# Layer 1 of the MLP issued and handed over per 128-column output block, with a new step order around it and a new split of the last group's pair moves

A Trainium2 kernel in raw Bass, reviewed for correctness before it was run.

## The reference

~~~python
import numpy as np
import jax
import jax.numpy as jnp
def _softmax(x, axis=-1):
    return jax.nn.softmax(x, axis=axis)
def _gelu(x):
    return jax.nn.gelu(x, approximate=True)
def _silu(x):
    return jax.nn.silu(x)
def _sigmoid(x):
    return jax.nn.sigmoid(x)
def _layernorm(x, axis=-1, eps=1e-05):
    m = jnp.mean(x, axis=axis, keepdims=True)
    v = jnp.var(x, axis=axis, keepdims=True)
    return (x - m) / jnp.sqrt(v + eps)
def _scatter_add(tgt, idx, src, axis=0):
    return tgt.at[idx].add(src)
def _segment_sum(src, seg, n):
    return jax.ops.segment_sum(src, seg, n)
kernel_name = 'mk_dlrm_tower_d1_rec_r8_b0b5d6'
def setup_inputs(seed: int=0):
    np.random.seed(seed)
    _w = jnp.asarray
    def _rec_inputs():
        import jax
        import jax.numpy as jnp
        _tk = jax.random.key(seed)
        dense_ctx = jax.random.normal(jax.random.fold_in(_tk, 190), (2048, 16), jnp.float32)
        ids = jnp.stack([jax.random.randint(jax.random.fold_in(_tk, 200 + f), (2048,), 0, v, jnp.int32) for f, v in enumerate([1250, 125000, 12500, 1000, 1250, 1000, 1250, 1250, 1250, 1250, 12500, 1250, 1250, 1250, 12500, 12500, 12500, 1000, 12500, 12500, 1250, 1000, 12500, 1250, 1000, 1250, 1250])], axis=1)
        tbl_0 = 0.05 * jax.random.normal(jax.random.fold_in(_tk, 500 + 0), (1250, 128), jnp.float32)
        tbl_1 = 0.05 * jax.random.normal(jax.random.fold_in(_tk, 500 + 1), (125000, 128), jnp.float32)
        tbl_2 = 0.05 * jax.random.normal(jax.random.fold_in(_tk, 500 + 2), (12500, 128), jnp.float32)
        tbl_3 = 0.05 * jax.random.normal(jax.random.fold_in(_tk, 500 + 3), (1000, 128), jnp.float32)
        tbl_4 = 0.05 * jax.random.normal(jax.random.fold_in(_tk, 500 + 4), (1250, 128), jnp.float32)
        tbl_5 = 0.05 * jax.random.normal(jax.random.fold_in(_tk, 500 + 5), (1000, 128), jnp.float32)
        tbl_6 = 0.05 * jax.random.normal(jax.random.fold_in(_tk, 500 + 6), (1250, 128), jnp.float32)
        tbl_7 = 0.05 * jax.random.normal(jax.random.fold_in(_tk, 500 + 7), (1250, 128), jnp.float32)
        tbl_8 = 0.05 * jax.random.normal(jax.random.fold_in(_tk, 500 + 8), (1250, 128), jnp.float32)
        tbl_9 = 0.05 * jax.random.normal(jax.random.fold_in(_tk, 500 + 9), (1250, 128), jnp.float32)
        tbl_10 = 0.05 * jax.random.normal(jax.random.fold_in(_tk, 500 + 10), (12500, 128), jnp.float32)
        tbl_11 = 0.05 * jax.random.normal(jax.random.fold_in(_tk, 500 + 11), (1250, 128), jnp.float32)
        tbl_12 = 0.05 * jax.random.normal(jax.random.fold_in(_tk, 500 + 12), (1250, 128), jnp.float32)
        tbl_13 = 0.05 * jax.random.normal(jax.random.fold_in(_tk, 500 + 13), (1250, 128), jnp.float32)
        tbl_14 = 0.05 * jax.random.normal(jax.random.fold_in(_tk, 500 + 14), (12500, 128), jnp.float32)
        tbl_15 = 0.05 * jax.random.normal(jax.random.fold_in(_tk, 500 + 15), (12500, 128), jnp.float32)
        tbl_16 = 0.05 * jax.random.normal(jax.random.fold_in(_tk, 500 + 16), (12500, 128), jnp.float32)
        tbl_17 = 0.05 * jax.random.normal(jax.random.fold_in(_tk, 500 + 17), (1000, 128), jnp.float32)
        tbl_18 = 0.05 * jax.random.normal(jax.random.fold_in(_tk, 500 + 18), (12500, 128), jnp.float32)
        tbl_19 = 0.05 * jax.random.normal(jax.random.fold_in(_tk, 500 + 19), (12500, 128), jnp.float32)
        tbl_20 = 0.05 * jax.random.normal(jax.random.fold_in(_tk, 500 + 20), (1250, 128), jnp.float32)
        tbl_21 = 0.05 * jax.random.normal(jax.random.fold_in(_tk, 500 + 21), (1000, 128), jnp.float32)
        tbl_22 = 0.05 * jax.random.normal(jax.random.fold_in(_tk, 500 + 22), (12500, 128), jnp.float32)
        tbl_23 = 0.05 * jax.random.normal(jax.random.fold_in(_tk, 500 + 23), (1250, 128), jnp.float32)
        tbl_24 = 0.05 * jax.random.normal(jax.random.fold_in(_tk, 500 + 24), (1000, 128), jnp.float32)
        tbl_25 = 0.05 * jax.random.normal(jax.random.fold_in(_tk, 500 + 25), (1250, 128), jnp.float32)
        tbl_26 = 0.05 * jax.random.normal(jax.random.fold_in(_tk, 500 + 26), (1250, 128), jnp.float32)
        _rk = jax.random.fold_in(_tk, 7)
        W_top1 = 0.0521996 * jax.random.normal(jax.random.fold_in(_tk, 801), (367, 512), jnp.float32)
        W_top2 = 0.0441942 * jax.random.normal(jax.random.fold_in(_tk, 802), (512, 256), jnp.float32)
        W_top3 = 0.0625 * jax.random.normal(jax.random.fold_in(_tk, 803), (256, 1), jnp.float32)
        b_top1 = jnp.zeros((512,), jnp.float32)
        b_top2 = jnp.zeros((256,), jnp.float32)
        return (dense_ctx, ids, tbl_0, tbl_1, tbl_2, tbl_3, tbl_4, tbl_5, tbl_6, tbl_7, tbl_8, tbl_9, tbl_10, tbl_11, tbl_12, tbl_13, tbl_14, tbl_15, tbl_16, tbl_17, tbl_18, tbl_19, tbl_20, tbl_21, tbl_22, tbl_23, tbl_24, tbl_25, tbl_26, W_top1, b_top1, W_top2, b_top2, W_top3)
    dense_ctx, ids, tbl_0, tbl_1, tbl_2, tbl_3, tbl_4, tbl_5, tbl_6, tbl_7, tbl_8, tbl_9, tbl_10, tbl_11, tbl_12, tbl_13, tbl_14, tbl_15, tbl_16, tbl_17, tbl_18, tbl_19, tbl_20, tbl_21, tbl_22, tbl_23, tbl_24, tbl_25, tbl_26, W_top1, b_top1, W_top2, b_top2, W_top3 = _rec_inputs()
    def _L0_rec_setup():
        import jax, jax.numpy as jnp
        import numpy as np
        B, F, D = (2048, 27, 128)
        _TRIL_I, _TRIL_J = np.tril_indices(F, k=-1)
        key = jax.random.key(seed)
        features = jax.random.normal(key, (B, F, D), dtype=jnp.float32)
        return {'features': features}
    _L0_rec_all = _L0_rec_setup()
    _L0_rec_in = {k: v for k, v in _L0_rec_all.items() if k in ()}
    del _L0_rec_all
    return {'dense_ctx': dense_ctx, 'ids': ids, 'tbl_0': tbl_0, 'tbl_1': tbl_1, 'tbl_2': tbl_2, 'tbl_3': tbl_3, 'tbl_4': tbl_4, 'tbl_5': tbl_5, 'tbl_6': tbl_6, 'tbl_7': tbl_7, 'tbl_8': tbl_8, 'tbl_9': tbl_9, 'tbl_10': tbl_10, 'tbl_11': tbl_11, 'tbl_12': tbl_12, 'tbl_13': tbl_13, 'tbl_14': tbl_14, 'tbl_15': tbl_15, 'tbl_16': tbl_16, 'tbl_17': tbl_17, 'tbl_18': tbl_18, 'tbl_19': tbl_19, 'tbl_20': tbl_20, 'tbl_21': tbl_21, 'tbl_22': tbl_22, 'tbl_23': tbl_23, 'tbl_24': tbl_24, 'tbl_25': tbl_25, 'tbl_26': tbl_26, 'W_top1': W_top1, 'b_top1': b_top1, 'W_top2': W_top2, 'b_top2': b_top2, 'W_top3': W_top3}
def reference(dense_ctx, ids, tbl_0, tbl_1, tbl_2, tbl_3, tbl_4, tbl_5, tbl_6, tbl_7, tbl_8, tbl_9, tbl_10, tbl_11, tbl_12, tbl_13, tbl_14, tbl_15, tbl_16, tbl_17, tbl_18, tbl_19, tbl_20, tbl_21, tbl_22, tbl_23, tbl_24, tbl_25, tbl_26, W_top1, b_top1, W_top2, b_top2, W_top3):
    import jax
    import jax.numpy as jnp
    def _L0_rec_ref(features):
        import jax, jax.numpy as jnp
        import numpy as np
        B, F, D = (2048, 27, 128)
        _TRIL_I, _TRIL_J = np.tril_indices(F, k=-1)
        xactions = jnp.einsum('bfd,bgd->bfg', features, features)
        activations = xactions[:, _TRIL_I, _TRIL_J]
        return activations
    e = jnp.stack([tbl_0[ids[:, 0]], tbl_1[ids[:, 1]], tbl_2[ids[:, 2]], tbl_3[ids[:, 3]], tbl_4[ids[:, 4]], tbl_5[ids[:, 5]], tbl_6[ids[:, 6]], tbl_7[ids[:, 7]], tbl_8[ids[:, 8]], tbl_9[ids[:, 9]], tbl_10[ids[:, 10]], tbl_11[ids[:, 11]], tbl_12[ids[:, 12]], tbl_13[ids[:, 13]], tbl_14[ids[:, 14]], tbl_15[ids[:, 15]], tbl_16[ids[:, 16]], tbl_17[ids[:, 17]], tbl_18[ids[:, 18]], tbl_19[ids[:, 19]], tbl_20[ids[:, 20]], tbl_21[ids[:, 21]], tbl_22[ids[:, 22]], tbl_23[ids[:, 23]], tbl_24[ids[:, 24]], tbl_25[ids[:, 25]], tbl_26[ids[:, 26]]], axis=1)
    z = _L0_rec_ref(e)
    z = z.reshape(z.shape[0], -1)
    h = jnp.concatenate([z, dense_ctx], axis=1)
    h = jnp.maximum(h @ W_top1 + b_top1, 0.0)
    h = jnp.maximum(h @ W_top2 + b_top2, 0.0)
    y = h @ W_top3
    return y
_drawn_inputs = setup_inputs
def setup_inputs(seed=0):
    import zlib
    import numpy as np
    out = dict(_drawn_inputs(seed))
    spreads = {'b_top1': (0.0, 0.1), 'b_top2': (0.0, 0.1)}
    factors = {}
    for name, (base, spread) in spreads.items():
        noise = np.random.default_rng([zlib.crc32(name.encode()), seed]).standard_normal(out[name].shape)
        drawn = base * np.exp(spread * noise) if base else spread * noise
        out[name] = jnp.asarray(drawn.astype(out[name].dtype))
    for name, factor in factors.items():
        out[name] = (out[name] * factor).astype(out[name].dtype)
    return out
~~~

## The kernel before

This version passed the check below.

~~~python
from contextlib import ExitStack
import numpy as np
import concourse.bass as bass
from concourse import mybir
F32 = mybir.dt.float32
F32R = mybir.dt.float32r
I32 = mybir.dt.int32
U32 = mybir.dt.uint32
ALU = mybir.AluOpType
ACT = mybir.ActivationFunctionType
P = 128
BATCH = 2048
FEATURES = 27
DIM = 128
DENSE = 16
VOCAB = [1250, 125000, 12500, 1000, 1250, 1000, 1250, 1250, 1250, 1250, 12500, 1250, 1250, 1250,
         12500, 12500, 12500, 1000, 12500, 12500, 1250, 1000, 12500, 1250, 1000, 1250, 1250]
HIDDEN1, HIDDEN2 = 512, 256
N_HOT = [10, 11, 11, 10, 11, 11, 11, 11]
MOST_HOT, LEAST_HOT = max(N_HOT), min(N_HOT)
HOT = sorted(range(FEATURES), key=lambda f: (VOCAB[f], f))[:MOST_HOT]
COLD = [f for f in range(FEATURES) if f not in HOT] + HOT[LEAST_HOT:]
ORDER = COLD + HOT[:LEAST_HOT]
MOST_COLD = FEATURES - LEAST_HOT
CHUNKS_OF = [-(-VOCAB[f] // P) for f in HOT]
CHUNK_AT = [sum(CHUNKS_OF[:k]) for k in range(MOST_HOT)]
ALL_CHUNKS = sum(CHUNKS_OF)
MAX_CHUNKS = max(CHUNKS_OF)
WIDTHS = sorted(set(CHUNKS_OF))
TILES = BATCH // P
GROUP_TILES = 2
COLS = GROUP_TILES * P
GROUPS = TILES // GROUP_TILES
LAST = GROUPS - 1
STRIPS = 4
STRIP = P // STRIPS
PAIR_COLS = FEATURES - 1
BANK_ROWS = 16
PAIR_BANKS = COLS // (STRIPS * BANK_ROWS)
TILE_BANKS = PAIR_BANKS // GROUP_TILES
FILL_RING = 4
IDS_RING = 6
ONE_HOT_RING = 20
RAW_SLOTS = 4
def hot_fills(g):
    return [(k, min(2, N_HOT[g] - k)) for k in range(0, N_HOT[g], 2)]
def cold_fills(g):
    n = FEATURES - N_HOT[g]
    return [(c, min(4, n - c)) for c in range(0, n, 4)]
def order():
    steps = []
    for g in range(GROUPS):
        hot = [("hot", g, j) for j in range(len(hot_fills(g)))]
        cold = [[("cold", g, t, j) for j in range(len(cold_fills(g)))] for t in range(GROUP_TILES)]
        b = g - 1
        if g == 0:
            steps += hot[:3] + cold[0] + hot[3:] + [("pairs", g, 0)]
            first_cold = cold[1]
            continue
        if b == 0:
            steps += [hot[0]] + first_cold[:2] + [("pairs", b, 1), first_cold[2], hot[1]] + first_cold[3:]
            steps += [("pairs", b, 2), ("pairs", b, 3)]
        else:
            steps += [hot[0], ("layer3", b - 1), ("pairs", b, 2), hot[1], ("pairs", b, 3)]
        steps += [hot[2]] + cold[0][:2] + [hot[3]] + cold[0][2:4] + hot[4:] + cold[0][4:]
        if g < LAST:
            steps += [("layer1", b, 0), ("layer1", b, 1), ("pairs", g, 0)] + cold[1][:2] + [("layer2", b, 0)]
            steps += [("pairs", g, 1)] + cold[1][2:] + [("layer2", b, 1)]
        else:
            steps += cold[1] + [("pairs", g, 0), ("pairs", g, 1), ("layer1", b, 0), ("pairs", g, 2), ("pairs", g, 3)]
            steps += [("layer1", b, 1), ("layer2", b, 0), ("layer2", b, 1)]
    return steps
STEPS = order()
def numbered(*kinds):
    return {step: n for n, step in enumerate(s for s in STEPS if s[0] in kinds)}
FILL = numbered("hot", "cold")
HOT_FILL = numbered("hot")
COLD_FILL = numbered("cold")
BANK = numbered("pairs")
WAITING = [step for step in FILL if step[0] == "hot" and step[1] == 1 and step[2] < 2]
NEXT_HOT = {a: b for a, b in zip(list(HOT_FILL), list(HOT_FILL)[1:])}
def is_early(step):
    return step[0] == "hot" and step[1] > 0 and step[2] < 2
def emptying():
    found, early = [], []
    for step in STEPS:
        if is_early(step):
            early.append(step)
        elif step in FILL:
            found.append(step)
        elif step[0] == "pairs" and step[2] == PAIR_BANKS - 1:
            found, early = found + early, []
    return {step: n for n, step in enumerate(found)}
EMPTIED = emptying()
RING = [step for step in FILL if step not in WAITING]
def ring_place(step):
    return RING.index(step)
def strips_of(engine, g, bank):
    if g == LAST:
        shares = {"dve": (3, 1, 2, 2), "act": (1, 3, 2, 2)}
    else:
        shares = {"dve": (2, 2, 0, 2), "act": (2, 2, STRIPS, 2)}
    n = shares[engine][bank]
    return tuple(range(n) if engine == "dve" else range(STRIPS - n, STRIPS))
def moved_through(engine, number):
    return sum(1 for _, g, bank in list(BANK)[:max(number, 0)] if strips_of(engine, g, bank))
def halves(k):
    n = CHUNKS_OF[k]
    return (0, n // 2), (n // 2, n)
def one_hot_parts():
    found, chunk = {}, 0
    for step in HOT_FILL:
        k0, n = hot_fills(step[1])[step[2]]
        for k in range(k0, k0 + n):
            for half, (c0, c1) in enumerate(halves(k)):
                found[step, k, half] = len(found), chunk
                chunk += c1 - c0
    return found
PARTS = one_hot_parts()
PART_ENDS = [first + halves(k)[half][1] - halves(k)[half][0] for (_, k, half), (_, first) in PARTS.items()]
def runs_of(step):
    k0, n = hot_fills(step[1])[step[2]]
    widths = CHUNKS_OF[k0:k0 + n]
    return [(w, widths.index(w), widths.index(w) + widths.count(w)) for w in sorted(set(widths))]
def localised_through(n):
    return sum(len(runs_of(step)) for step in list(HOT_FILL)[:n + 1])
def parts_through(step):
    return max(number for (s, _, _), (number, _) in PARTS.items() if s == step) + 1
def parts_in_the_way(end):
    return sum(1 for last in ([0] + PART_ENDS)[:-1] if last < end - ONE_HOT_RING)
PAIRS = FEATURES * (FEATURES - 1) // 2
CHUNKS = -(-(PAIRS + DENSE) // P)
HIGH = FEATURES - STRIPS * CHUNKS
LOW_SLOTS = -(-(HIGH - 1) // STRIPS)
SLOTS = LOW_SLOTS + CHUNKS
K2 = HIDDEN1 // P
M2 = HIDDEN2 // P
Z_MOVES = HIGH
def place(i):
    strip = (i - 1) % STRIPS
    return strip, SLOTS - len(range(strip, PAIR_COLS, STRIPS)) + (i - 1) // STRIPS
def homes():
    filled = {i: i for i in range(HIGH, FEATURES)}
    found = {}
    def put(name, n, high):
        strip, slot = place(high)
        found[name] = strip, slot - LOW_SLOTS, filled[high]
        filled[high] += n
    put(0, DENSE, STRIP - DENSE)
    for low in reversed(range(1, HIGH)):
        put(low, low, min(filled, key=lambda i: (filled[i], i)))
    assert all(PAIR_COLS <= n <= STRIP for n in filled.values())
    return found
HOMES = homes()
ALL_LOWS = list(range(1, HIGH)) + [0]
def lows_by(engine, t):
    movers = (("sp", "pool"), ("pool", "sp"))[t]
    return [low for n, low in enumerate(ALL_LOWS) if movers[n % len(movers)] == engine]
def contraction_rows():
    def pair(i, j):
        hi, lo = max(ORDER[i], ORDER[j]), min(ORDER[i], ORDER[j])
        return hi * (hi - 1) // 2 + lo
    rows = [None] * (CHUNKS * P)
    for i in range(1, FEATURES):
        if i < HIGH:
            strip, chunk, first = HOMES[i]
        else:
            strip, chunk, first = place(i)[0], place(i)[1] - LOW_SLOTS, 0
        at = chunk * P + STRIP * strip + first
        rows[at:at + i] = [pair(i, j) for j in range(i)]
    strip, chunk, first = HOMES[0]
    at = chunk * P + STRIP * strip + first
    rows[at:at + DENSE] = range(PAIRS, PAIRS + DENSE)
    return rows
def wait_count(engine, semaphore, count):
    if count > 0:
        engine.wait_ge(semaphore, count)
def build(nc, ids, ids_hot, tables, dense, w1, w2, vectors_dram, out):
    with ExitStack() as ctx:
        def sb(name, shape, dtype=F32):
            return ctx.enter_context(nc.sbuf_tensor(name, shape, dtype))
        def sem(name):
            return ctx.enter_context(nc.semaphore(name))
        ids_sb = sb("ids_sb", [P, TILES * FEATURES], I32)
        rows = sb("rows", [P, GROUP_TILES, MOST_COLD, DIM])
        hot_ids = sb("hot_ids", [P, IDS_RING, 2 * COLS], I32)
        table_hi = sb("table_hi", [P, ALL_CHUNKS, DIM], F32R)
        table_lo = sb("table_lo", [P, ALL_CHUNKS, DIM], F32R)
        one_hot = sb("one_hot", [P, ONE_HOT_RING, COLS], F32R)
        first_row_int = sb("first_row_int", [P, len(WIDTHS)], I32)
        first_row = sb("first_row", [P, len(WIDTHS)])
        ident = sb("ident", [P, P])
        et = sb("et", [P, COLS, FEATURES])
        w1_sb = sb("w1_sb", [P, CHUNKS, HIDDEN1])
        w2_sb = sb("w2_sb", [P, K2, HIDDEN2])
        vectors = sb("vectors", [P, K2 + 2 * M2])
        b1_sb, b2_sb, w3_sb = vectors[:, 0:K2], vectors[:, K2:K2 + M2], vectors[:, K2 + M2:K2 + 2 * M2]
        y_row = sb("y_row", [1, COLS])
        work = sb("work", [P, max(SLOTS + K2 + M2, (RAW_SLOTS - 1) * MAX_CHUNKS * DIM // COLS), COLS])
        spent_ids = hot_ids[:, :, :].rearrange("p s (h c) -> p (s h) c", c=COLS).bitcast(F32)
        homes_of_pairs = [work[:, 0:SLOTS, :]] * LAST + [spent_ids[:, 0:SLOTS, :]]
        zt = [home[:, LOW_SLOTS:SLOTS, :] for home in homes_of_pairs]
        low_cols = [home[:, 0:LOW_SLOTS, :] for home in homes_of_pairs]
        h1, h2 = work[:, SLOTS:SLOTS + K2, :], work[:, SLOTS + K2:SLOTS + K2 + M2, :]
        work_flat = work[:, :, :].rearrange("p a b -> p (a b)")
        raw = [work_flat[:, s * MAX_CHUNKS * DIM:(s + 1) * MAX_CHUNKS * DIM] for s in range(RAW_SLOTS - 1)]
        raw.append(w1_sb[:, :, :].rearrange("p a b -> p (a b)"))
        fill_ps = [ctx.enter_context(nc.psum_tensor(f"fill_ps{i}", [P, 512], F32)) for i in range(FILL_RING)]
        pair_ps = [ctx.enter_context(nc.psum_tensor(f"pair_ps{i}", [P, 512], F32)) for i in range(2)]
        mlp_ps = [ctx.enter_context(nc.psum_tensor(f"mlp_ps{i}", [P, 512], F32)) for i in range(2)]
        y_ps = [mlp_ps[0][STRIP * t:STRIP * t + 1, COLS:COLS + P] for t in range(GROUP_TILES)]
        y_last_ps = [pair_ps[t][0:1, 0:P] for t in range(GROUP_TILES)]
        first_ids_in = sem("first_ids_in")
        ids_in = sem("ids_in")
        rows_in = [[sem(f"rows_in{t}_{j}") for j in range(-(-MOST_COLD // 4))] for t in range(GROUP_TILES)]
        hot_ids_in = [sem(f"hot_ids_in{s}") for s in range(IDS_RING)]
        raw_in = [sem(f"raw_in{s}") for s in range(RAW_SLOTS)]
        hi_made = sem("hi_made")
        lo_made = sem("lo_made")
        hot_made = sem("hot_made")
        hot_used = sem("hot_used")
        consts = sem("consts")
        ident_ok = sem("ident_ok")
        first_row_ok = sem("first_row_ok")
        hot_ids_local = sem("hot_ids_local")
        cold_full = sem("cold_full")
        fill_moved = sem("fill_moved")
        pair_full = sem("pair_full")
        pair_moved_v = sem("pair_moved_v")
        pair_moved_a = sem("pair_moved_a")
        zt_clear = sem("zt_clear")
        z_in = sem("z_in")
        z_last_in = [sem(f"z_last_in{t}") for t in range(GROUP_TILES)]
        z_last_by_pool = [sem(f"z_last_by_pool{t}") for t in range(GROUP_TILES)]
        w_in = sem("w_in")
        h1_full = sem("h1_full")
        h1_done = sem("h1_done")
        h2_full = sem("h2_full")
        h2_done = sem("h2_done")
        y_full = sem("y_full")
        y_done = sem("y_done")
        stored = sem("stored")
        N_W = CHUNKS + 3
        block = ctx.enter_context(nc.Block())
        def wait_moved(engine, number):
            wait_count(engine, pair_moved_v, moved_through("dve", number))
            wait_count(engine, pair_moved_a, moved_through("act", number))
        def complete_zt(engine, g, c0, c1, lows, landed):
            wait_moved(engine, BANK["pairs", g, c1 // (COLS // PAIR_BANKS) - 1] + 1)
            for low in lows:
                strip, chunk, first = HOMES[low]
                row = STRIP * strip + first
                if low == 0:
                    engine.dma_start(zt[g][row:row + DENSE, chunk, c0:c1],
                                     dense[:, g * COLS + c0:g * COLS + c1]).then_inc(landed, 16)
                else:
                    from_row, slot = STRIP * place(low)[0], place(low)[1]
                    engine.dma_start(zt[g][row:row + low, chunk, c0:c1],
                                     low_cols[g][from_row:from_row + low, slot, c0:c1]).then_inc(landed, 16)
        def gathered(g, t, j):
            return 16 * sum(cold_fills(i)[j][1] for i in range(g + 1) if j < len(cold_fills(i)))
        def fill_psum(step):
            return mlp_ps[WAITING.index(step)] if step in WAITING else fill_ps[ring_place(step) % FILL_RING]
        def mlp_psum(m):
            return mlp_ps[m // 2][:, (m % 2) * COLS:(m % 2 + 1) * COLS]
        def h1_last_psum(t, m):
            return fill_ps[2 * t + m // 2][:, (m % 2) * P:(m % 2 + 1) * P]
        def h2_last_psum(t, m):
            return (mlp_ps, fill_ps)[t][m][:, 0:P]
        def raw_table(k):
            return raw[k % RAW_SLOTS][:, 0:CHUNKS_OF[k] * DIM].rearrange("p (c d) -> p c d", d=DIM)
        def load_hot_ids(engine, step):
            _, g, j = step
            k0, n = hot_fills(g)[j]
            slot = HOT_FILL[step] % IDS_RING
            engine.dma_start(hot_ids[:, slot, 0:n * COLS],
                             ids_hot[g, k0 * COLS:(k0 + n) * COLS].partition_broadcast(P)
                             ).then_inc(hot_ids_in[slot], 16)
        def move_pairs(engine, g, bank, strips, moved, copy):
            if not strips:
                return
            engine.wait_ge(pair_full, BANK["pairs", g, bank] + 1)
            for s in strips:
                frm = pair_ps[bank % 2][STRIP * s:STRIP * s + PAIR_COLS, 0:BANK_ROWS * PAIR_COLS].rearrange(
                    "p (r g) -> p g r", r=BANK_ROWS)
                at = bank // TILE_BANKS * P + s * STRIP + bank % TILE_BANKS * BANK_ROWS
                for q in range(STRIPS):
                    last = copy(homes_of_pairs[g][STRIP * q:STRIP * q + PAIR_COLS, place(q + 1)[1]:, at:at + BANK_ROWS],
                                frm[:, q::STRIPS, :])
            last.then_inc(moved, 1)
        @block.sync
        def _(sp):
            def load_table(k):
                wait_count(sp, lo_made, k - RAW_SLOTS + 1)
                sp.dma_start(raw[k % RAW_SLOTS][:, 0:CHUNKS_OF[k] * DIM],
                             tables[HOT[k]].rearrange("(p c) d -> p (c d)", p=P)).then_inc(raw_in[k % RAW_SLOTS], 16)
            sp.dma_start(ids_sb[:, 0:FEATURES], ids[:, 0:FEATURES]).then_inc(first_ids_in, 16)
            for k in range(3):
                load_table(k)
            sp.dma_start(ids_sb[:, FEATURES:], ids[:, FEATURES:]).then_inc(ids_in, 16)
            for k in range(3, MOST_HOT):
                load_table(k)
            def store(g):
                sp.wait_ge(y_done, g + (GROUP_TILES if g == LAST else 1))
                sp.dma_start(out[0:1, g * COLS:(g + 1) * COLS], y_row[0:1, :]).then_inc(stored, 16)
            fills = list(HOT_FILL)
            for step in STEPS:
                if step[0] == "hot" and HOT_FILL[step] + IDS_RING < len(fills):
                    sp.wait_ge(hot_made, parts_through(step))
                    load_hot_ids(sp, fills[HOT_FILL[step] + IDS_RING])
                elif step[0] == "pairs" and step[2] == PAIR_BANKS - 1 and step[1] < LAST:
                    complete_zt(sp, step[1], 0, COLS, ALL_LOWS, z_in)
                elif step == ("pairs", LAST, 1):
                    complete_zt(sp, LAST, 0, P, lows_by("sp", 0), z_last_in[0])
                elif step == ("pairs", LAST, PAIR_BANKS - 1):
                    complete_zt(sp, LAST, P, COLS, lows_by("sp", 1), z_last_in[1])
                if step[0] == "pairs" and step[1] > 0 and step[2] == PAIR_BANKS - 1:
                    store(step[1] - 1)
            store(LAST)
            sp.wait_ge(stored, 16 * GROUPS)
        @block.gpsimd
        def _(pool):
            for n, width in enumerate(WIDTHS):
                nc.gpsimd.iota(first_row_int[:, n:n + 1], pattern=[[0, 1]], base=0,
                               channel_multiplier=width).then_inc(consts, 1)
            nc.gpsimd.memset(ident[:, :], 0.0).then_inc(ident_ok, 1)
            pool.wait_ge(ident_ok, 1)
            nc.gpsimd.affine_select(out=ident[:, :], in_=ident[:, :], compare_op=ALU.not_equal, fill=1.0, base=0,
                                    pattern=[[-1, P]], channel_multiplier=1).then_inc(ident_ok, 1)
            pool.wait_ge(first_ids_in, 16)
            for g in range(GROUPS):
                for t in range(GROUP_TILES):
                    tile = g * GROUP_TILES + t
                    if tile == 1:
                        pool.wait_ge(ids_in, 16)
                    for j, (c0, n) in enumerate(cold_fills(g)):
                        if g > 0:
                            freed = ("cold", g - 1, t, min(j, len(cold_fills(g - 1)) - 1))
                            pool.wait_ge(cold_full, COLD_FILL[freed] + 1)
                        for c in range(c0, c0 + n):
                            f = COLD[c]
                            nc.gpsimd.indirect_dma_start(
                                out=rows[:, t, c, :], out_offset=None, in_=tables[f],
                                in_offset=bass.IndirectOffsetOnAxis(
                                    ap=ids_sb[:, tile * FEATURES + f:tile * FEATURES + f + 1].bitcast(U32), axis=0),
                            ).then_inc(rows_in[t][j], 16)
            complete_zt(pool, LAST, 0, P, lows_by("pool", 0), z_last_by_pool[0])
            complete_zt(pool, LAST, P, COLS, lows_by("pool", 1), z_last_by_pool[1])
        @block.tensor
        def _(pe):
            def fill_bank(step):
                if step in RING[FILL_RING:]:
                    pe.wait_ge(fill_moved, EMPTIED[RING[ring_place(step) - FILL_RING]] + 1)
                return fill_psum(step)
            def transposes(step):
                _, g, t, j = step
                c0, n = cold_fills(g)[j]
                pe.wait_ge(rows_in[t][j], gathered(g, t, j))
                bank = fill_bank(step)
                for c in range(n):
                    last = nc.tensor.transpose(bank[:, c * P:(c + 1) * P], rows[:, t, c0 + c, :], ident[:, :])
                last.then_inc(cold_full, 1)
            def look_up(step):
                _, g, j = step
                k0, n = hot_fills(g)[j]
                bank = fill_bank(step)
                for k in range(k0, k0 + n):
                    if all(N_HOT[i] <= k for i in range(g)):
                        pe.wait_ge(hi_made, k + 1)
                        pe.wait_ge(lo_made, k + 1)
                    to = bank[:, (k - k0) * COLS:(k - k0 + 1) * COLS]
                    for half, (c0, c1) in enumerate(halves(k)):
                        part, first = PARTS[step, k, half]
                        pe.wait_ge(hot_made, part + 1)
                        for c in range(c0, c1):
                            hot = one_hot[:, (first + c - c0) % ONE_HOT_RING, :]
                            nc.tensor.matmul(to, table_hi[:, CHUNK_AT[k] + c, :], hot, start=(c == 0), stop=False)
                            last = nc.tensor.matmul(to, table_lo[:, CHUNK_AT[k] + c, :], hot,
                                                    start=False, stop=(c == CHUNKS_OF[k] - 1))
                        last.then_inc(hot_used, 1)
            def row_pairs(step):
                _, g, bank = step
                t = bank // TILE_BANKS
                if bank % TILE_BANKS == 0:
                    pe.wait_ge(fill_moved, 1 + max(EMPTIED["cold", g, t, len(cold_fills(g)) - 1],
                                                   EMPTIED["hot", g, len(hot_fills(g)) - 1]))
                wait_moved(pe, BANK[step] - 1)
                for r in range(BANK_ROWS):
                    for s in range(STRIPS):
                        row = t * P + s * STRIP + bank % TILE_BANKS * BANK_ROWS + r
                        last = nc.tensor.matmul(
                            pair_ps[bank % 2][32 * s:32 * s + PAIR_COLS, r * PAIR_COLS:(r + 1) * PAIR_COLS],
                            et[:, row, 0:FEATURES - 1], et[:, row, 1:FEATURES], start=True, stop=True)
                last.then_inc(pair_full, 1)
            def layer1(g, half):
                if half == 0:
                    if g == 0:
                        pe.wait_ge(w_in, 16 * N_W)
                        pe.wait_ge(fill_moved, 1 + max(EMPTIED[step] for step in WAITING))
                    pe.wait_ge(z_in, (g + 1) * (16 * Z_MOVES))
                    wait_count(pe, y_done, g)
                for m in range(half * K2 // 2, (half + 1) * K2 // 2):
                    for c in range(CHUNKS):
                        last = nc.tensor.matmul(mlp_psum(m), w1_sb[:, c, m * P:(m + 1) * P], zt[g][:, c, :],
                                                start=(c == 0), stop=(c == CHUNKS - 1))
                last.then_inc(h1_full, 1)
            def layer1_last(t):
                pe.wait_ge(z_last_in[t], 16 * (Z_MOVES - len(lows_by("pool", t))))
                pe.wait_ge(z_last_by_pool[t], 16 * len(lows_by("pool", t)))
                for m in range(K2):
                    for c in range(CHUNKS):
                        last = nc.tensor.matmul(h1_last_psum(t, m), w1_sb[:, c, m * P:(m + 1) * P],
                                                zt[LAST][:, c, t * P:(t + 1) * P], start=(c == 0), stop=(c == CHUNKS - 1))
                    if m % 2 == 1:
                        last.then_inc(h1_full, 1)
            def layer2(g, m):
                for c in range(K2):
                    if m == 0:
                        pe.wait_ge(h1_done, g * K2 + max(c, 1) + 1)
                    last = nc.tensor.matmul(mlp_ps[m][:, 0:COLS], w2_sb[:, c, m * P:(m + 1) * P], h1[:, c, :],
                                            start=(c == 0), stop=(c == K2 - 1))
                last.then_inc(h2_full, 1)
            def layer2_last(t):
                for m in range(M2):
                    for c in range(K2):
                        if m == 0:
                            pe.wait_ge(h1_done, (LAST + t) * K2 + c + 1)
                        last = nc.tensor.matmul(h2_last_psum(t, m), w2_sb[:, c, m * P:(m + 1) * P],
                                                h1[:, c, t * P:(t + 1) * P], start=(c == 0), stop=(c == K2 - 1))
                    last.then_inc(h2_full, 1)
            def layer3(g):
                for c in range(M2):
                    pe.wait_ge(h2_done, g * M2 + c + 1)
                    for t in range(GROUP_TILES):
                        last = nc.tensor.matmul(y_ps[t], w3_sb[:, c:c + 1], h2[:, c, t * P:(t + 1) * P],
                                                start=(c == 0), stop=(c == M2 - 1))
                last.then_inc(y_full, 1)
            def layer3_last(t):
                wait_moved(pe, len(BANK))
                for c in range(M2):
                    pe.wait_ge(h2_done, (LAST + t) * M2 + c + 1)
                    last = nc.tensor.matmul(y_last_ps[t], w3_sb[:, c:c + 1], h2[:, c, t * P:(t + 1) * P],
                                            start=(c == 0), stop=(c == M2 - 1))
                last.then_inc(y_full, 1)
            pe.wait_ge(ident_ok, 2)
            for step in STEPS:
                if step[0] == "hot":
                    look_up(step)
                elif step[0] == "cold":
                    transposes(step)
                elif step[0] == "pairs":
                    row_pairs(step)
                elif step[0] == "layer1":
                    layer1(step[1], step[2])
                elif step[0] == "layer2":
                    layer2(step[1], step[2])
                else:
                    layer3(step[1])
            pe.wait_ge(fill_moved, len(FILL))
            layer1_last(0)
            layer3(LAST - 1)
            layer1_last(1)
            pe.wait_ge(y_done, LAST)
            layer2_last(0)
            layer2_last(1)
            layer3_last(0)
            layer3_last(1)
        @block.scalar
        def _(act):
            for step in list(HOT_FILL)[:IDS_RING]:
                load_hot_ids(act, step)
            def load_weights(step):
                if step[0] == "cold" and step[1:3] == (0, 1) and step[3] < CHUNKS:
                    c = step[3]
                    act.wait_ge(lo_made, MOST_HOT)
                    act.dma_start(w1_sb[:, c, :], w1[c * P:(c + 1) * P, :]).then_inc(w_in, 16)
                elif step in (("hot", 1, 2), ("hot", 1, 3)):
                    c = K2 // 2 * (step[2] - 2)
                    act.dma_start(w2_sb[:, c:c + K2 // 2, :], w2[c * P:(c + K2 // 2) * P, :].rearrange(
                        "(c p) n -> p c n", p=P)).then_inc(w_in, 16)
                    if c == 0:
                        act.dma_start(vectors[:, :], vectors_dram).then_inc(w_in, 16)
            def make_high(k):
                act.wait_ge(raw_in[k % RAW_SLOTS], 16 * (k // RAW_SLOTS + 1))
                nc.scalar.copy(table_hi[:, CHUNK_AT[k]:CHUNK_AT[k] + CHUNKS_OF[k], :],
                               raw_table(k)).then_inc(hi_made, 1)
            def move_cold(step):
                _, g, t, j = step
                c0, n = cold_fills(g)[j]
                act.wait_ge(cold_full, COLD_FILL[step] + 1)
                nc.scalar.copy(et[:, t * P:(t + 1) * P, c0:c0 + n].rearrange("p r f -> p f r"),
                               fill_psum(step)[:, 0:n * P].rearrange("p (f r) -> p f r", f=n)
                               ).then_inc(fill_moved, 1)
            def move_hot(step):
                _, g, j = step
                k0, n = hot_fills(g)[j]
                slot = ORDER.index(HOT[k0])
                if j == 0:
                    wait_count(act, pair_full, g * PAIR_BANKS)
                act.wait_ge(hot_used, parts_through(step))
                nc.scalar.copy(et[:, :, slot:slot + n].rearrange("p r f -> p f r"),
                               fill_psum(step)[:, 0:n * COLS].rearrange("p (f r) -> p f r", f=n)
                               ).then_inc(fill_moved, 1)
            def relu1(g, m):
                act.wait_ge(h1_full, g * (K2 // 2) + m // 2 + 1)
                nc.scalar.activation(h1[:, m, :], mlp_psum(m), ACT.Relu, bias=b1_sb[:, m:m + 1]).then_inc(h1_done, 1)
            def relu1_last(t, m):
                act.wait_ge(h1_full, (LAST + t) * (K2 // 2) + m // 2 + 1)
                nc.scalar.activation(h1[:, m, t * P:(t + 1) * P], h1_last_psum(t, m), ACT.Relu,
                                     bias=b1_sb[:, m:m + 1]).then_inc(h1_done, 1)
            def relu2(g, m):
                act.wait_ge(h2_full, g * M2 + m + 1)
                nc.scalar.activation(h2[:, m, :], mlp_ps[m][:, 0:COLS], ACT.Relu,
                                     bias=b2_sb[:, m:m + 1]).then_inc(h2_done, 1)
            def relu2_last(t, m):
                act.wait_ge(h2_full, (LAST + t) * M2 + m + 1)
                nc.scalar.activation(h2[:, m, t * P:(t + 1) * P], h2_last_psum(t, m), ACT.Relu,
                                     bias=b2_sb[:, m:m + 1]).then_inc(h2_done, 1)
            def pairs(step):
                _, g, bank = step
                if bank == 0:
                    if g in (0, LAST):
                        act.wait_ge(zt_clear, 1 if g == 0 else 2)
                    if g < LAST:
                        wait_count(act, z_in, g * (16 * Z_MOVES))
                move_pairs(act, g, bank, strips_of("act", g, bank), pair_moved_a, nc.scalar.copy)
            def output(g):
                act.wait_ge(y_full, g + 1)
                wait_count(act, stored, 16 * g)
                nc.scalar.copy(y_row[0:1, 0:P], y_ps[0])
                nc.scalar.copy(y_row[0:1, P:COLS], y_ps[1]).then_inc(y_done, 1)
            early = []
            for k in range(4):
                make_high(k)
            for step in STEPS:
                if step[0] == "hot":
                    if step[1] == 0:
                        for k in range(2 * step[2] + 4, min(2 * step[2] + 6, MOST_HOT)):
                            make_high(k)
                    if is_early(step):
                        early.append(step)
                        continue
                    move_hot(step)
                    load_weights(step)
                elif step[0] == "cold":
                    move_cold(step)
                    load_weights(step)
                elif step[0] == "pairs":
                    pairs(step)
                    if step[2] == PAIR_BANKS - 1:
                        for filled in early:
                            move_hot(filled)
                        early = []
                        if 0 < step[1] < LAST:
                            output(step[1] - 1)
                elif step[0] == "layer1":
                    if step[1:] == (0, 0):
                        act.wait_ge(w_in, 16 * N_W)
                    for m in range(step[2] * K2 // 2, (step[2] + 1) * K2 // 2):
                        relu1(step[1], m)
                elif step[0] == "layer2":
                    relu2(step[1], step[2])
            for t in range(GROUP_TILES):
                for m in range(K2):
                    relu1_last(t, m)
            for t in range(GROUP_TILES):
                for m in range(M2):
                    relu2_last(t, m)
        @block.vector
        def _(dve):
            dve.wait_ge(consts, len(WIDTHS))
            nc.vector.tensor_copy(first_row[:, :], first_row_int[:, :]).then_inc(first_row_ok, 1)
            dve.wait_ge(first_row_ok, 1)
            def make_low(k):
                c0, c1 = CHUNK_AT[k], CHUNK_AT[k] + CHUNKS_OF[k]
                dve.wait_ge(raw_in[k % RAW_SLOTS], 16 * (k // RAW_SLOTS + 1))
                dve.wait_ge(hi_made, k + 1)
                nc.vector.tensor_tensor(table_lo[:, c0:c1, :], raw_table(k), table_hi[:, c0:c1, :].bitcast(F32),
                                        ALU.subtract).then_inc(lo_made, 1)
            def localise_ids(step):
                slot = HOT_FILL[step] % IDS_RING
                dve.wait_ge(hot_ids_in[slot], 16 * (HOT_FILL[step] // IDS_RING + 1))
                for width, k0, k1 in runs_of(step):
                    ids = hot_ids[:, slot, k0 * COLS:k1 * COLS]
                    n = WIDTHS.index(width)
                    nc.vector.tensor_scalar(ids.bitcast(F32), ids, first_row[:, n:n + 1], None, ALU.subtract
                                            ).then_inc(hot_ids_local, 1)
            def make_one_hots(step, k):
                slot = HOT_FILL[step] % IDS_RING
                k0 = hot_fills(step[1])[step[2]][0]
                ids = hot_ids[:, slot, (k - k0) * COLS:(k - k0 + 1) * COLS].bitcast(F32)
                dve.wait_ge(hot_ids_local, localised_through(HOT_FILL[step]))
                for half, (c0, c1) in enumerate(halves(k)):
                    part, first = PARTS[step, k, half]
                    wait_count(dve, hot_used, parts_in_the_way(first + c1 - c0))
                    wait_count(dve, hot_made, part)
                    for c in range(c0, c1):
                        last = nc.vector.tensor_scalar(one_hot[:, (first + c - c0) % ONE_HOT_RING, :], ids,
                                                       float(c), None, ALU.is_equal)
                    last.then_inc(hot_made, 1)
            def output_last(t):
                dve.wait_ge(y_full, LAST + t + 1)
                nc.vector.tensor_copy(y_row[0:1, t * P:(t + 1) * P], y_last_ps[t]).then_inc(y_done, 1)
            def tables_of(step):
                k0, n = hot_fills(step[1])[step[2]]
                return range(k0, k0 + n)
            localise_ids(("hot", 0, 0))
            for step in HOT_FILL:
                if step[1] == 0:
                    for k in tables_of(step):
                        make_low(k)
                        make_one_hots(step, k)
                        if k == tables_of(step)[0]:
                            localise_ids(NEXT_HOT[step])
            for k in range(N_HOT[0], MOST_HOT):
                make_low(k)
            dve.wait_ge(lo_made, MOST_HOT)
            nc.vector.memset(zt[0], 0.0).then_inc(zt_clear, 1)
            dve.wait_ge(zt_clear, 1)
            for step in STEPS:
                if step[0] == "hot" and NEXT_HOT.get(step, ("hot", 0, 0))[1] > 0:
                    following = NEXT_HOT[step]
                    for k in tables_of(following):
                        make_one_hots(following, k)
                        if k == tables_of(following)[0] and following in NEXT_HOT:
                            localise_ids(NEXT_HOT[following])
                elif step[0] == "pairs":
                    _, g, bank = step
                    if bank == 0 and g < LAST:
                        wait_count(dve, z_in, g * (16 * Z_MOVES))
                    elif bank == 0:
                        dve.wait_ge(hot_made, len(PARTS))
                        nc.vector.memset(zt[LAST], 0.0).then_inc(zt_clear, 1)
                        dve.wait_ge(zt_clear, 2)
                    move_pairs(dve, g, bank, strips_of("dve", g, bank), pair_moved_v, nc.vector.tensor_copy)
            dve.wait_ge(y_full, LAST)
            dve.wait_ge(stored, 16 * (LAST - 1))
            nc.vector.tensor_copy(y_row[0:1, 0:P], y_ps[0])
            nc.vector.tensor_copy(y_row[0:1, P:COLS], y_ps[1]).then_inc(y_done, 1)
            dve.wait_ge(stored, 16 * LAST)
            for t in range(GROUP_TILES):
                output_last(t)
def kernel(**inputs):
    import concourse.bacc as bacc
    from concourse.bass_utils import run_bass_kernel_spmd
    nc = bacc.Bacc("TRN2", target_bir_lowering=False, num_devices=1)
    arrays = {}
    def dram(name, array):
        array = np.ascontiguousarray(array)
        arrays[name] = array
        return nc.dram_tensor(name, array.shape, mybir.dt.from_np(array.dtype), kind="ExternalInput").ap()
    def by_tile(columns):
        n = columns.shape[1]
        return columns.reshape(P, TILES, n).transpose(2, 1, 0).reshape(n, BATCH)
    ids_np = np.asarray(inputs["ids"])
    hot_np = by_tile(ids_np[:, HOT]).reshape(MOST_HOT, GROUPS, COLS).transpose(1, 0, 2).reshape(GROUPS, MOST_HOT * COLS)
    ids = dram("ids_d", ids_np.reshape(P, TILES * FEATURES))
    ids_hot = dram("ids_hot_d", hot_np)
    tables = []
    for f in range(FEATURES):
        rows = np.asarray(inputs[f"tbl_{f}"])
        if f in HOT:
            rows = np.concatenate([rows, np.zeros((-len(rows) % P, DIM), rows.dtype)])
        tables.append(dram(f"tbl_{f}_d", rows))
    dense = dram("dense_d", by_tile(np.asarray(inputs["dense_ctx"])))
    w1_np = np.zeros((CHUNKS * P, HIDDEN1), np.float32)
    for row, source in enumerate(contraction_rows()):
        if source is not None:
            w1_np[row] = inputs["W_top1"][source]
    w1 = dram("w1_d", w1_np)
    w2 = dram("w2_d", inputs["W_top2"])
    vectors = dram("vectors_d", np.concatenate(
        [np.asarray(inputs[name]).reshape(-1, P).T for name in ("b_top1", "b_top2", "W_top3")], axis=1))
    out = nc.dram_tensor("out_d", (1, BATCH), F32, kind="ExternalOutput").ap()
    build(nc, ids, ids_hot, tables, dense, w1, w2, vectors, out)
    result = run_bass_kernel_spmd(nc, [arrays], core_ids=[0])
    return np.ascontiguousarray(result.results[0]["out_d"].reshape(TILES, P).T).reshape(BATCH, 1)
~~~

## The change

The first MLP layer was issued in two halves, each covering two output blocks, and the ScalarE ReLU waited for a whole half. The change makes each of the four 128-wide output blocks its own step with its own `h1_full` increment, so that each ReLU can start as soon as its block is complete. In the last group the four blocks are interleaved with the four pair banks to keep TensorE busy while pairs are moved. The second hot fill of group 1 moves later, and the last group's pair strips are shared 2/2 between VectorE and ScalarE from bank 1 on.

~~~diff
--- before.py
+++ after.py
@@ -57,19 +57,22 @@
             steps += hot[:3] + cold[0] + hot[3:] + [("pairs", g, 0)]
             first_cold = cold[1]
             continue
         if b == 0:
-            steps += [hot[0]] + first_cold[:2] + [("pairs", b, 1), first_cold[2], hot[1]] + first_cold[3:]
-            steps += [("pairs", b, 2), ("pairs", b, 3)]
+            steps += [hot[0]] + first_cold[:2] + [("pairs", b, 1)] + first_cold[2:]
+            steps += [("pairs", b, 2), hot[1], ("pairs", b, 3)]
         else:
             steps += [hot[0], ("layer3", b - 1), ("pairs", b, 2), hot[1], ("pairs", b, 3)]
         steps += [hot[2]] + cold[0][:2] + [hot[3]] + cold[0][2:4] + hot[4:] + cold[0][4:]
+        layer1 = [("layer1", b, m) for m in range(HIDDEN1 // P)]
         if g < LAST:
-            steps += [("layer1", b, 0), ("layer1", b, 1), ("pairs", g, 0)] + cold[1][:2] + [("layer2", b, 0)]
+            steps += layer1 + [("pairs", g, 0)] + cold[1][:2] + [("layer2", b, 0)]
             steps += [("pairs", g, 1)] + cold[1][2:] + [("layer2", b, 1)]
         else:
-            steps += cold[1] + [("pairs", g, 0), ("pairs", g, 1), ("layer1", b, 0), ("pairs", g, 2), ("pairs", g, 3)]
-            steps += [("layer1", b, 1), ("layer2", b, 0), ("layer2", b, 1)]
+            steps += cold[1]
+            for bank in range(PAIR_BANKS):
+                steps += [("pairs", g, bank), layer1[bank]]
+            steps += [("layer2", b, 0), ("layer2", b, 1)]
     return steps
 STEPS = order()
 def numbered(*kinds):
     return {step: n for n, step in enumerate(s for s in STEPS if s[0] in kinds)}
@@ -96,9 +99,9 @@
 def ring_place(step):
     return RING.index(step)
 def strips_of(engine, g, bank):
     if g == LAST:
-        shares = {"dve": (3, 1, 2, 2), "act": (1, 3, 2, 2)}
+        shares = {"dve": (3, 2, 2, 2), "act": (1, 2, 2, 2)}
     else:
         shares = {"dve": (2, 2, 0, 2), "act": (2, 2, STRIPS, 2)}
     n = shares[engine][bank]
     return tuple(range(n) if engine == "dve" else range(STRIPS - n, STRIPS))
@@ -391,29 +394,27 @@
                         last = nc.tensor.matmul(
                             pair_ps[bank % 2][32 * s:32 * s + PAIR_COLS, r * PAIR_COLS:(r + 1) * PAIR_COLS],
                             et[:, row, 0:FEATURES - 1], et[:, row, 1:FEATURES], start=True, stop=True)
                 last.then_inc(pair_full, 1)
-            def layer1(g, half):
-                if half == 0:
+            def layer1(g, m):
+                if m == 0:
                     if g == 0:
                         pe.wait_ge(w_in, 16 * N_W)
                         pe.wait_ge(fill_moved, 1 + max(EMPTIED[step] for step in WAITING))
                     pe.wait_ge(z_in, (g + 1) * (16 * Z_MOVES))
                     wait_count(pe, y_done, g)
-                for m in range(half * K2 // 2, (half + 1) * K2 // 2):
-                    for c in range(CHUNKS):
-                        last = nc.tensor.matmul(mlp_psum(m), w1_sb[:, c, m * P:(m + 1) * P], zt[g][:, c, :],
-                                                start=(c == 0), stop=(c == CHUNKS - 1))
+                for c in range(CHUNKS):
+                    last = nc.tensor.matmul(mlp_psum(m), w1_sb[:, c, m * P:(m + 1) * P], zt[g][:, c, :],
+                                            start=(c == 0), stop=(c == CHUNKS - 1))
                 last.then_inc(h1_full, 1)
             def layer1_last(t):
                 pe.wait_ge(z_last_in[t], 16 * (Z_MOVES - len(lows_by("pool", t))))
                 pe.wait_ge(z_last_by_pool[t], 16 * len(lows_by("pool", t)))
                 for m in range(K2):
                     for c in range(CHUNKS):
                         last = nc.tensor.matmul(h1_last_psum(t, m), w1_sb[:, c, m * P:(m + 1) * P],
                                                 zt[LAST][:, c, t * P:(t + 1) * P], start=(c == 0), stop=(c == CHUNKS - 1))
-                    if m % 2 == 1:
-                        last.then_inc(h1_full, 1)
+                    last.then_inc(h1_full, 1)
             def layer2(g, m):
                 for c in range(K2):
                     if m == 0:
                         pe.wait_ge(h1_done, g * K2 + max(c, 1) + 1)
@@ -501,12 +502,12 @@
                 nc.scalar.copy(et[:, :, slot:slot + n].rearrange("p r f -> p f r"),
                                fill_psum(step)[:, 0:n * COLS].rearrange("p (f r) -> p f r", f=n)
                                ).then_inc(fill_moved, 1)
             def relu1(g, m):
-                act.wait_ge(h1_full, g * (K2 // 2) + m // 2 + 1)
+                act.wait_ge(h1_full, g * K2 + m + 1)
                 nc.scalar.activation(h1[:, m, :], mlp_psum(m), ACT.Relu, bias=b1_sb[:, m:m + 1]).then_inc(h1_done, 1)
             def relu1_last(t, m):
-                act.wait_ge(h1_full, (LAST + t) * (K2 // 2) + m // 2 + 1)
+                act.wait_ge(h1_full, (LAST + t) * K2 + m + 1)
                 nc.scalar.activation(h1[:, m, t * P:(t + 1) * P], h1_last_psum(t, m), ACT.Relu,
                                      bias=b1_sb[:, m:m + 1]).then_inc(h1_done, 1)
             def relu2(g, m):
                 act.wait_ge(h2_full, g * M2 + m + 1)
@@ -555,10 +556,9 @@
                             output(step[1] - 1)
                 elif step[0] == "layer1":
                     if step[1:] == (0, 0):
                         act.wait_ge(w_in, 16 * N_W)
-                    for m in range(step[2] * K2 // 2, (step[2] + 1) * K2 // 2):
-                        relu1(step[1], m)
+                    relu1(step[1], step[2])
                 elif step[0] == "layer2":
                     relu2(step[1], step[2])
             for t in range(GROUP_TILES):
                 for m in range(K2):
~~~

## The check

The check is the build for the chip, then a run in the instruction-level simulator with its race detector on. The run must end, and the outputs must be finite and agree with the reference within bounds. The ways it can end:

A. it passes
B. a data race: two accesses to the same memory (SBUF, PSUM or DRAM) that nothing orders, a PSUM bank conflict among them
C. a semaphore race: a wait that different increments can meet, or an increment or clear that is not ordered with a wait and can change what the wait sees
D. deadlock or hang: instructions wait on each other for ever, whether the build finds the cycle, the simulator stops, or the run times out
E. NaN or inf turns up in an output or on the way
F. wrong values: finite, but they differ from the reference by more than the check allows
G. a read of memory that was never written or still holds another tile's data, or an access out of bounds
H. the build refuses the kernel: no space, an operand or instruction that the hardware rules do not allow, or a check of the builder such as low-precision accumulation
I. the chip stops the program with an error

## The review, before the run

**Layer 1 PSUM banks (greatest risk).** `mlp_psum(m)` is `mlp_ps[m // 2][:, (m % 2) * COLS:(m % 2 + 1) * COLS]`. Blocks 0 and 1 therefore share one 2 KiB bank, and blocks 2 and 3 share the other. All 128 partitions are used, so all four quadrants are shared as well.

Before, `h1_full` rose once per half, after both blocks of a bank were written. Now `last.then_inc(h1_full, 1)` fires after each `m`, and `relu1` waits for `g * K2 + m + 1`.

With g=0, ScalarE passes `h1_full >= 1` and reads `mlp_ps[0][:, 0:256]`. TensorE goes straight on to m=1 and writes `mlp_ps[0][:, 256:512]`. `layer1` waits only under `if m == 0`, so nothing orders block 1's matmuls after `relu1(g, 0)`. Blocks 2 and 3 do the same in `mlp_ps[1]`.

The bytes are disjoint, but the Trainium skill's PSUM page says a TensorE write and a ScalarE read collide on bank × quadrant, disjoint columns included. The overlap is realistic: m=1 is three fp32 matmuls of 256 columns, issued back to back behind the increment.

The surrounding code keeps that bank rule. `layer2` waits `max(c, 1) + 1`, so both ReLUs of bank 0 finish before it is overwritten. `pe.wait_ge(y_done, LAST)` guards `mlp_ps[0]` although the y columns and the layer 2 columns do not overlap.

**Last-group interleave.** `pairs(7, 1)` sits between `layer1(6, 0)` and `layer1(6, 1)`, but it waits only for pair moves through (6, 3). ScalarE makes those before `relu1(6, 0)`. The extra work may separate the accesses in time but does not order them.

**`layer1_last`.** The condition `if m % 2 == 1` is gone. `h1_last_psum(t, m)` puts m=0 and m=1 in `fill_ps[2 * t]`. `relu1_last(t, 0)` can read columns 0:128 while TensorE writes 128:256. This is the same fault.

**Semaphore counts.** `h1_full` gets 7·4 = 28 increments from groups 0–6 and 8 from the last tiles. `relu1_last` starts at `(LAST + t) * K2 + 1` = 29. `h1_done` still counts 28 + 8. Each has one incrementing engine, so there is no semaphore race.

**Deadlock in group 1.** `hot(1, 1)` now follows `pairs(0, 2)`. Its one-hots are made by VectorE at the step `hot(1, 0)`. Of the pair moves, `pairs(0, 2)` needs only those of (0, 0), and `pairs(0, 3)` those through (0, 1). VectorE waits for `hot_used` of `hot(1, 1)` only after it has moved (0, 0) and (0, 1). No cycle.

**Fill ring.** `EMPTIED`, `RING` and `FILL` derive from `STEPS`, and both early fills still precede `pairs(0, 3)`. The waiting fills in `mlp_ps` are still guarded by `fill_moved` at g=0, m=0.

**Pair strips.** The shares (3,2,2,2) and (1,2,2,2) add to 4 per bank and are all nonzero, so `moved_through` still counts. The two engines read different quadrants.

**`zt` reuse.** For g < LAST all four blocks precede `pairs(g, 0)` on TensorE, so `pair_full` orders the overwrite after the reads. Group 7 uses `spent_ids`, so interleaving there overwrites nothing that layer 1 of group 6 reads.

**`h1` reuse.** `layer2(g - 1)` precedes `layer1(g)` on TensorE, and `relu1(g, m)` waits on the latter.

**Written bits.** Block 1's `start` clears the bank's bits, but block 0 is already finished and its data stays. No accumulation group is open across it.

**Shapes and numerics.** Operands, weight slices and accumulation order over `CHUNKS` = 3 are unchanged.

**Least trust.** The per-`m` `last.then_inc(h1_full, 1)` in `layer1`, with two blocks in one bank. The same increment in `layer1_last` comes next.

Chances: A 9%, B 85%, C 1%, D 2%, E 0.5%, F 1%, G 0.5%, H 0.5%, I 0.5%.

Forecast: B.

## The result

The version failed with a data race.

~~~text
PsumBankConflict: PSUM bank conflict (core 0): Activation READ(mlp_ps0) and the earlier PE WRITE(mlp_ps0) both use PSUM bank 6, partitions 0-31, and nothing orders them: the earlier instruction is PE instruction #692 and engine Activation is only synchronized with PE instructions through #689. Two engines may not access one 2048-byte PSUM bank within the same 32-partition quadrant at the same time, reads included and whether or not their bytes overlap (here partitions 0-127 on PE and 0-127 on Activation): the bank is one single-ported RAM per partition and the hardware does not arbitrate. On trn2 the NEFF runs to completion and NRT reports TRAINIUM_NC_ERROR_TYPE_PSUM_COLLISION (NRT_EXEC_COMPLETED_WITH_ERR, code 1004), a colliding read can return corrupted data and a colliding Activation or DVE write is mostly dropped; measured for every pairing of a PE write, an Activation read or write and a DVE read or write in one block, clean across quadrants and across banks. Order the two with a semaphore wait, or put them on different banks. (neuron-cc's scheduler fences such pairs, in a pass concourse does not run; Tile serializes the accesses to each PSUM bank.)
Prior Instruction I-1975 :  PE Matmult out=[dt.float32@mlp_ps0_set+256:[[512, 128], [1, 256]]] in=[dt.float32@work_set+1536:[[3840, 128], [1, 256]], dt.float32@w1_sb_set+1152:[[1536, 128], [1, 128]]] start_tensor_calc=False stop_tensor_calc=True tile_size=(128, 128) tile_position=(0, 0)  update:S[h1_full]++1
Current Instruction I-5920 : ACT Activation wait:S[h1_full]>=1 out=[dt.float32@work_set+1792:[[3840, 128], [1, 256]]] in=[dt.float32@mlp_ps0_set:[[512, 128], [1, 256]], dt.float32@vectors_set:[[8, 128], [1, 1]], 1, 0] func=ActivationFunctionType.Relu  update:S[h1_done]++1
~~~

## The repair

A later version passed the same check. Against the failing version:

~~~diff
--- before.py
+++ after.py
@@ -503,10 +503,10 @@
                                fill_psum(step)[:, 0:n * COLS].rearrange("p (f r) -> p f r", f=n)
                                ).then_inc(fill_moved, 1)
             def relu1(g, m):
-                act.wait_ge(h1_full, g * K2 + m + 1)
+                act.wait_ge(h1_full, g * K2 + m // 2 * 2 + 2)
                 nc.scalar.activation(h1[:, m, :], mlp_psum(m), ACT.Relu, bias=b1_sb[:, m:m + 1]).then_inc(h1_done, 1)
             def relu1_last(t, m):
-                act.wait_ge(h1_full, (LAST + t) * K2 + m + 1)
+                act.wait_ge(h1_full, (LAST + t) * K2 + m // 2 * 2 + 2)
                 nc.scalar.activation(h1[:, m, t * P:(t + 1) * P], h1_last_psum(t, m), ACT.Relu,
                                      bias=b1_sb[:, m:m + 1]).then_inc(h1_done, 1)
             def relu2(g, m):
@@ -557,7 +557,9 @@
                 elif step[0] == "layer1":
                     if step[1:] == (0, 0):
                         act.wait_ge(w_in, 16 * N_W)
-                    relu1(step[1], step[2])
+                    if step[2] % 2 == 1:
+                        relu1(step[1], step[2] - 1)
+                        relu1(step[1], step[2])
                 elif step[0] == "layer2":
                     relu2(step[1], step[2])
             for t in range(GROUP_TILES):
~~~

## Which parts matter

Each of these was run through the same check:

- only the part of the repair at lines 506 to 509 (from `act.wait_ge(h1_full, g * K2 + m + 1)`) of the failing version: passed the check
- only the part of the repair at lines 560 to 560 (from `relu1(step[1], step[2])`) of the failing version: failed with a data race, as before

## Why

**The lines.** Two layer 1 blocks share a PSUM bank: `mlp_psum(m)` is `mlp_ps[m // 2][:, (m % 2) * COLS:(m % 2 + 1) * COLS]`. Each block is all 128 partitions by 256 fp32 columns, so two fill the 512 columns of the bank. In the failing version `last.then_inc(h1_full, 1)` fires after every block, and `relu1` opens on `act.wait_ge(h1_full, g * K2 + m + 1)`. In `layer1` the waits stand under `if m == 0`, so TensorE does not wait for block 0's ReLU before block 1.

**The order of events.** The message fixes the trip.
- The ReLU waits for `S[h1_full]>=1`, which is g=0, m=0.
- It writes `work_set+1792` = 7·256. With CHUNKS=3, HIGH=15, LOW_SLOTS=4 and SLOTS=7, that is `h1[:, 0, :]`.
- It reads `mlp_ps0_set` from column 0.
- The earlier TensorE instruction reads `w1_sb_set+1152` = 2·512 + 128, which is c=2, m=1.
- It reads `work_set+1536` = 6·256, the third chunk of `zt`, and writes `mlp_ps0_set+256`.

So it is the last matmul of block 1. One increment orders ScalarE after block 0 only. The gap from #689 to #692 is three instructions, which fits the three matmuls of block 1. Nothing orders them with the read, in either direction. The bytes are disjoint, but the bank and the quadrants are the same.

In the version before, one increment covered a whole half, so both blocks of a bank were written before either was read.

**The repair.** The new waits do the work: `g * K2 + m // 2 * 2 + 2` and its twin in `relu1_last`. For m=0 and 1 they ask for two blocks, and for m=2 and 3 they ask for four. Each layer 1 ReLU's read then follows both blocks written to its bank. This is a real ordering, so it cures the fault. It also gives back the handover per bank, so the early start of the first ReLU is gone. The later overwrite by `layer2` was already ordered by its wait on `max(c, 1) + 1`.

The runs of parts decide. The two waits alone passed. The other part, which issues both ReLUs at the odd step, failed with a data race as before. With the old count, `relu1(0, 0)` still waits for one increment, and issuing it at the odd step orders nothing against TensorE.

By reading, that second part only lets ScalarE move the next pair bank of the last group before it waits for two blocks. Its effect on time is not run.

**What is not settled.** The tool stopped at group 0. By reading, groups 1 to 6 and `layer1_last` have the same fault: `h1_last_psum` puts two blocks in one `fill_ps` bank. Neither was reported separately, and the wait in `relu1_last` was not run apart from the one in `relu1`. Placing blocks 0 and 1 in different banks, with matching waits, might keep the early ReLU. That is not run.

The new step order and the 2/2 strip shares stayed in the version that passed, so they do not by themselves fail the check.

## On a chip

Yes, it can do harm whenever the ReLU's read overlaps block 1's matmuls in time. The Trainium skill's PSUM page reports that a TensorE write and a ScalarE read on one bank and quadrant, disjoint columns included, raise a collision: the run ends with status 1004 and the read mostly returns wrong data. The tool message gives the same status and says that a colliding read can return corrupted data; no chip run of this kernel is shown.

## The review in hindsight

The review was right, and it named the pair of instructions that the tool reported. The deciding step was to evaluate `mlp_psum(m)` for m=0 and m=1, see one bank, and then set the new increment per block against the waits under `if m == 0`: "nothing orders block 1's matmuls after `relu1(g, 0)`". It did not let disjoint columns close the question.

It also used the neighbouring code as evidence that the kernel keeps a rule per bank, through `max(c, 1) + 1` in `layer2`. Its point that the last-group interleave "may separate the accesses in time but does not order them" applies equally to issuing the ReLUs at the odd step without the new waits. The deadlock and count checks agree with the repaired version, which keeps the increments and the step order and passes. No real flaw stands out.

## What to carry to other kernels

When a handover is made finer, compare its new unit with the PSUM bank. If two units share a bank and its quadrants, the reader of the first must be ordered with the writer of the second, even though their columns are disjoint. Look for the wait itself: moving an instruction later in its own engine's program does not by itself order it against another engine. Check which writes to the bank the reader's wait covers, what the next writer of that bank waits for, and, if the units are put in separate banks, what guards the reuse of each.
